# A change to a kernel

A Trainium2 kernel in Tile. Each change is traced through the code before it is run; then its result is given, and at the end why.

## The inputs

From the reference program:

~~~python
kernel_name = 'mk_conv_seq_d2_conv_nchw256_82dc86'
~~~

The reference program's inputs, by name, type and shape:

~~~text
x: float32 [2, 256, 64, 64]
L0_conv_conv_w: float32 [64, 256, 3, 3]
L0_conv_conv_b: float32 [64]
L0_conv_bn_gamma: float32 [64]
L0_conv_bn_beta: float32 [64]
L0_conv_bn_mean: float32 [64]
L0_conv_bn_var: float32 [64]
L0_conv_prelu_w: float32 [1]
L1_conv_g_w: float32 [128, 256]
L1_conv_g_b: float32 [128]
L1_conv_theta_w: float32 [128, 256]
L1_conv_theta_b: float32 [128]
L1_conv_phi_w: float32 [128, 256]
L1_conv_phi_b: float32 [128]
L1_conv_wf_w: float32 [1, 256]
L1_conv_wf_b: float32 [1]
L1_conv_wz_w: float32 [256, 128]
L1_conv_wz_b: float32 [256]
L1_conv_bn_gamma: float32 [256]
L1_conv_bn_beta: float32 [256]
L1_conv_bn_mean: float32 [256]
L1_conv_bn_var: float32 [256]
~~~

## The kernel

This version passes the check below. Parts that the changes do not touch are left out, as marked.

~~~python
from contextlib import ExitStack
import concourse.bass as bass
from concourse import mybir
from concourse.bass import ds, ts
from concourse.masks import make_identity
from concourse._compat import with_exitstack
F32 = mybir.dt.float32
BF16 = mybir.dt.bfloat16
I32 = mybir.dt.int32
U32 = mybir.dt.uint32
I16 = mybir.dt.int16
AF = mybir.ActivationFunctionType
ALU = mybir.AluOpType
AX = mybir.AxisListType
PSUM = bass.MemoryType.PSUM
DRAM = bass.MemoryType.DRAM
P = 128
HW = 64
N = HW * HW
CB = 512
# ... lines 21 to 23 left out
CR = 64
CI = 128
G = 2
# ... lines 27 to 29 left out
UN = 2 * CB
NU = N // UN
# ... lines 32 to 35 left out
CG = CI + 3
CS = 2 * CI + 1
TH = 16
NR = 16
# ... lines 40 to 58 left out
class Task:
    def __init__(self, cost, fn, rank, after, lat, take, free, tie):
        self.cost, self.fn, self.rank, self.lat, self.tie = cost, fn, rank, lat, tie
        self.take, self.free = take, free
# ... lines 63 to 65 left out
        self.after = after
class Ring:
    def __init__(self, n):
        self.n, self.holds = n, []
    def hold(self):
        return Hold(self)
# ... lines 72 to 74 left out
class Plan:
    LAG, OWN = 0.2, 0.06
    def __init__(self):
        self.free = {e: 0.0 for e in "PDAGS"}
        self.open = {e: [] for e in "PDAGS"}
        self.count, self.now, self.left = 0, 0.0, 0
    def task(self, cost, fn, rank=0, after=(), lat=0.0, take=None, free=None, **engines):
        self.count += 1
        t = Task(cost, fn, rank, tuple(after), lat, take, free, self.count)
        self.left += 1
        for d in t.after:
            if d.end is None:
                d.users.append(t)
                t.waits += 1
        if not t.waits:
            self.offer(t)
        return t
    def gate(self):
        t = self.task({"S": 0.0}, lambda: None, -99, [Task(0, None, 0, (), 0, None, None, 0)])
        return t
    def let_go(self, t, after):
        t.after = tuple(after)
        for d in t.after:
            if d.end is None:
                d.users.append(t)
# ... lines 100 to 103 left out
    def offer(self, t):
        for e in t.cost:
            t.ready[e] = max(
                [0.0 if t.after else self.now] + [d.end + d.lat + ((0.0 if e == "P" else self.OWN) if d.engine == e else self.LAG) for d in t.after]
            )
            self.open[e].append(t)
    def begin(self, t, e):
        at = max(t.ready[e], self.free[e])
        if t.take:
            r = t.take.ring
# ... lines 114 to 130 left out
    def run(self, until=lambda: False):
        while self.left and not until():
# ... lines 133 to 141 left out
            if t.take:
                t.take.ring.holds.append(t.take)
            if t.free:
                for h in t.free:
                    h.freed = t.end + t.lat
# ... lines 147 to 155 left out
def sparse_path(ctx: ExitStack, tc, a, out, rows_i):
# ... lines 157 to 162 left out
    room = ctx.enter_context(tc.tile_pool(name="room", bufs=1))
    work = ctx.enter_context(tc.tile_pool(name="work", bufs=2))
# ... lines 165 to 169 left out
    wu = one.tile([P, CT * 15, CR], F32, name="wu", tag="wu")
# ... lines 171 to 177 left out
    for b in range(B):
# ... lines 179 to 184 left out
        xs.append(x_sb)
# ... lines 186 to 201 left out
    wb = tp[:, 2].rearrange("p (d o) -> p d o", d=2)
    wc = tp[:, 3].rearrange("p (k o) -> p k o", k=CT)
    def weights():
# ... lines 205 to 211 left out
        for d in range(2):
            nc.vector.tensor_copy(wb[:, d], vci[:, 2 + d : 3 + d].to_broadcast([P, CI]))
        for kc in range(CT):
            nc.vector.tensor_copy(wc[:, kc], b1[:, kc : kc + 1].to_broadcast([P, CI]))
    def weight_products():
        pw = ps_av.tile([P, 2, CT + 1], F32, name="pw", tag="av")
        for kc in range(CT):
            nc.tensor.matmul(pw[:, 0, kc : kc + 1], lhsT=ph_sb[:, ts(kc, P)], rhs=vci[:, 3:4], start=True, stop=True)
            nc.tensor.matmul(pw[:, 1, kc : kc + 1], lhsT=th_sb[:, ts(kc, P)], rhs=vci[:, 2:3], start=True, stop=True)
        nc.tensor.matmul(pw[:, 0, CT : CT + 1], lhsT=wb[:, 0], rhs=vci[:, 0:1], start=True, stop=False)
        nc.tensor.matmul(pw[:, 0, CT : CT + 1], lhsT=wb[:, 1], rhs=vci[:, 1:2], start=False, stop=True)
        nc.vector.tensor_copy(gw_sb[:, :, CI], pw[:, 0, 0:CT])
        nc.vector.tensor_copy(gw_sb[:, :, CI + 1], pw[:, 0, 0:CT])
        nc.vector.tensor_copy(gw_sb[:, :, CI + 2], pw[:, 1, 0:CT])
        nc.vector.tensor_add(gb_sb[:, CI : CI + 1], pw[:, 0, CT : CT + 1], vci[:, 4:5])
        nc.vector.memset(gb_sb[:, CI + 1 : CG], 0.0)
    def weight_biases():
        pc = ps_av.tile([P, CG], F32, name="pc", tag="av")
# ... lines 230 to 240 stand in the diff
    w5 = w_sb.rearrange("p k (y x) o -> p k y x o", x=3)
    def tap_sums():
        for kc in range(CT):
            u, v = us[:, 0, kc], us[:, 1, kc]
            nc.vector.tensor_add(v, w5[:, kc, :, 0], w5[:, kc, :, 2])
            nc.vector.tensor_add(u, v, w5[:, kc, :, 1])
            nc.vector.tensor_sub(v, v, w5[:, kc, :, 1])
        nc.vector.tensor_scalar_mul(us, us, 0.5)
    def taps(j, kc, dy):
        return us[:, j - 1, kc, dy] if j in (1, 2) else w5[:, kc, dy, j - j // 2]
    vs = [{}, {}]
    def pair_of(b, j):
        if j not in vs[b]:
            vs[b][j] = room.tile([P, CT, HW, HH], F32, name=f"v{j}_{b}", tag=f"S{j}")
        return vs[b][j]
    def combine(b, part, on, rank, after):
# ... lines 257 to 267 left out
        def inner(j, kc):
            v = pair_of(b, j)[:, kc, r0:r1]
            if j == 1:
                engine.tensor_tensor(out=v, in0=x0[:, kc], in1=x1[:, kc], op=ALU.add)
            else:
                engine.tensor_tensor(out=v, in0=x1[:, kc], in1=x0[:, kc], op=ALU.subtract)
        done = {}
        for j, fn, cost in ((0, outer, (0.87, 1.37)), (3, outer, (0.87, 1.37)), (1, inner, (0.67, 1.05)), (2, inner, (0.67, 1.05))):
            for kc in range(CT):
                c = {on: cost[on == "G"]}
                done[j, kc] = plan.task(c, lambda fn=fn, j=j, kc=kc: fn(j, kc), rank, after(kc))
        return done
    def conv(b, parts, rank, ready):
        got_e = {}
        def e_of():
            if not got_e:
                got_e[0] = room.tile([P, NCB, CB], F32, name=f"e_{b}", tag=f"S{4 + b}")
# ... lines 285 to 288 left out
        def taps_of(jp, g, n, j, dy):
# ... lines 290 to 292 left out
            for kc in range(CT):
                for h in range(2):
                    r = R * (2 * jp + h)
                    r0, r1 = max(r, 1 - dy), min(r + R, HW + 1 - dy)
                    nc.tensor.matmul(
                        d[jp, g][ts(h, CR), n, (r0 - r) * HH : (r1 - r) * HH],
# ... lines 299 to 303 left out
        def scaled(jp):
            c = d[jp, "c"] = work.tile([P, 2, R * HH], F32, name=f"c_{b}_{jp}", tag="wa")
            nc.scalar.activation(c[:, 0], d[jp, "in"][:, 0], AF.Identity, bias=b0, scale=s0)
            nc.scalar.activation(c[:, 1], d[jp, "in"][:, 1], AF.Identity, scale=s0)
        def outer(jp):
            c, ps = d[jp, "c"], d[jp, "out"]
            y = d[jp, "y"] = work.tile([P, R * HH, 2], F32, name=f"y_{b}_{jp}", tag="wb")
            nc.vector.scalar_tensor_tensor(y[:, :, 0], ps[:, 0], s0, c[:, 0], ALU.mult, ALU.add)
            nc.vector.scalar_tensor_tensor(y[:, :, 1], ps[:, 1], ns0, c[:, 0], ALU.mult, ALU.add)
        def into_e(jp):
# ... lines 314 to 319 left out
            nc.vector.scalar_tensor_tensor(e_of()[:, jp], y, 0.0, t, ALU.max, ALU.add)
        def across(jp, h):
            nc.sync.dma_start(out=e_of()[ts(1 - h, CR), NCB // 2 + jp], in_=e_of()[ts(h, CR), jp])
        for jp in range(NCB // 2):
# ... lines 324 to 327 left out
            for g, js in order:
                h = holds[g] = ring_av.hold()
                for n, j in enumerate(js):
                    for dy in (1, 0, 2):
                        after = [ready, *(parts[jp][j, kc] for kc in range(CT))] if dy == 1 else []
                        if n or dy != 1:
                            after.append(t)
                        t = plan.task(
                            {"P": 0.92}, lambda jp=jp, g=g, n=n, j=j, dy=dy: taps_of(jp, g, n, j, dy), rank, after,
                            take=h if (n, dy) == (0, 1) else None,
                        )
                        all_pe.append(t)
                ends[g] = t
            hc, hy = ring_y.hold(), ring_b.hold()
            t = plan.task({"A": 1.05}, lambda jp=jp: scaled(jp), rank - 30, [ends["in"], ready], take=hc, free=[holds["in"]])
            t = plan.task({"D": 0.96}, lambda jp=jp: outer(jp), rank - 30, [t, ends["out"]], take=hy, free=[holds["out"]])
            t = plan.task({"D": 2.05}, lambda jp=jp: into_e(jp), rank - 30, [t], free=[hc, hy])
            there.append(t)
            copied.append([plan.task({"S": 0.1}, lambda jp=jp, h=h: across(jp, h), rank - 30, [t], lat=2.6) for h in range(2)])
        return e_of, all_pe, there, copied
    def thresholds(b, e_of, there, rank):
        et = dram.tile([N, CR], F32, name=f"et_{b}")
        ev = et.rearrange("(j d p) c -> j p d c", d=4, p=P)
        d = {}
        both = {"thr": None, "nthr": None, "lim": None}
        def turned(jp):
            e = e_of()
            ps = d[jp, "ps"] = ps_sim.tile([P, 2, 4, P], F32, name=f"tr_{b}_{jp}", tag="sim")
            for i in range(4):
                for h in range(2):
                    nc.tensor.transpose(ps[:, h, i, 0:CR], e[ts(h, CR), jp, ts(i, P)], ident[ts(h, CR), ts(h, CR)])
        def copied(jp):
            es = d[jp, "es"] = work.tile([P, 2, 4, CR], F32, name=f"es_{b}_{jp}", tag="wa")
            nc.scalar.copy(es, d[jp, "ps"][:, :, :, 0:CR])
# ... lines 362 to 377 stand in the diff
            lim = both["lim"][:, ts(jp, 8)]
            nc.vector.tensor_scalar(lim, c, 1.5 * SLACK_REL, 1.0 + 1.5 * SLACK, ALU.mult, ALU.add)
        limited, saved = [], []
        for jp in range(NCB // 2):
# ... lines 382 to 391 stand in the diff
        for h in range(2):
            nc.tensor.matmul(ps[:, ts(h, CB)], lhsT=lhs(h), rhs=e[ts(h, CR), q], start=True, stop=True)
        return ps
    def survey(b, e_of, both, there, copied, limited, accs, rank, ready):
        d, got_s = {}, {}
        def shared():
            if not got_s:
                got_s["over"] = small.tile([P, NT, NU], F32, name=f"over_{b}", tag="over")
                nc.vector.memset(got_s["over"], 0.0)
                got_s["top"] = one.tile([P, NT, 8], F32, name=f"top_{b}", tag="m8")
                nc.vector.memset(got_s["top"], -3.0e38)
                nc.vector.memset(got_s["top"][:, :, 0], 3.0e38)
                got_s["col"] = small.tile([P, NT], F32, name=f"col_{b}", tag="col")
                nc.vector.memset(got_s["col"][:, 0 : NT // NU], -3.0e38)
        first = plan.task({"D": 0.3}, shared, rank - 1, [ready])
# ... lines 407 to 416 stand in the diff
        def rows_over(i, q):
            ps = d.pop((i, q))
            nc.scalar.activation(
                ps, ps, AF.Relu, bias=both["nthr"][:, i : i + 1], accum_out=got_s["over"][:, i, q : q + 1]
            )
        def row_top(i, q):
            nc.vector.max(got_s["top"][:, i], d.pop((i, q)))
            nc.vector.memset(both["lim"][:, i : i + 1], 0.0)
        def own_row(e, i, q):
            (row_top if e == "D" else rows_over)(i, q)
        def turned(q, g, acc):
            ps = d["turn", q, g] = ps_av.tile([P, 4, P], F32, name=f"ct_{b}_{q}_{g}", tag="av")
            for k in range(4):
                nc.tensor.transpose(ps[:, k], acc[:, ts(4 * g + k, P)], ident)
        def column_top(q, g):
            nc.vector.tensor_reduce(got_s["col"][:, ds(8 * q + 4 * g, 4)], d["turn", q, g], AX.X, ALU.max)
        rest, turns, pes = [first], {}, []
        n = 0
        def one_unit(i, q):
            nonlocal n
            n += 1
            r = rank + n / 100.0
            h = ring_sim.hold()
            t = plan.task(
                {"P": 0.87}, lambda: product(i, q), r, [there[q], there[i // 8], *copied[i // 8], first], take=h
            )
            pes.append(t)
            if q == i // 8:
                rest.append(plan.task({"D": 1.3, "A": 1.21}, lambda e: own_row(e, i, q), r, [t, limited[i // 8]], free=[h]))
# ... lines 446 to 455 stand in the diff
        for q in range(1, NU):
            steps = [(i, q) for i in range(8 * q)]
            own = [(i, q - 1) for i in range(8 * (q - 1), 8 * q)]
            for k, s in enumerate(steps):
                one_unit(*s)
            acc = accs[q % len(accs)]
            turns[q] = []
            for g in range(2):
                h = ring_av.hold()
                t = plan.task({"P": 0.5}, lambda q=q, g=g, acc=acc: turned(q, g, acc), rank - 1, [chain[q]], take=h)
                turns[q].append(t)
                rest.append(plan.task({"D": 0.7}, lambda q=q, g=g: column_top(q, g), rank - 1, [t], free=[h]))
            for s in own:
# ... lines 469 to 471 left out
        def listing():
# ... lines 473 to 475 left out
            nc.vector.tensor_reduce(flag, over, AX.X, ALU.add)
            nc.vector.tensor_tensor(flag, flag, both["lim"], ALU.is_gt)
            nc.vector.tensor_tensor(top, top, thr[:, :, None].to_broadcast([P, NT, 8]), ALU.is_gt)
            nc.vector.tensor_reduce(more, top, AX.X, ALU.add)
# ... lines 480 to 484 left out
    def listed(b, et, flag_of, saved, flagged, got, rank, free_mask, free_ec):
# ... lines 486 to 492 left out
        def places():
            flag, pp = flag_of(), d["pp"]
            keep = d["keep"] = small.tile([NT, P], BF16, name=f"keep_{b}", tag="keep")
            nc.vector.tensor_scalar(keep, pp[0:NT, 2], -1.0, 2.0, ALU.mult, ALU.add)
            run = small.tile([P, NT], F32, name=f"run_{b}", tag="run")
            nc.vector.tensor_tensor_scan(run, onesq[:, 0:NT], pp[:, 1, 0:NT], 0.0, ALU.mult, ALU.add)
# ... lines 499 to 504 left out
            for k in range(2, KB):
                nc.vector.scalar_tensor_tensor(hi, pos, float(k * P), hi, ALU.is_ge, ALU.add)
            lo = d["lo"] = small.tile([P, NT], F32, name=f"lo_{b}", tag="lo")
            nc.vector.scalar_tensor_tensor(lo, hi, -float(P), pos, ALU.mult, ALU.add)
            off = small.tile([P, NT], F32, name=f"off_{b}", tag="off")
            nc.vector.tensor_scalar(off, flag, -float(2 * N), float(2 * N), ALU.mult, ALU.add)
# ... lines 511 to 548 left out
        def indices():
# ... lines 550 to 552 left out
            nc.vector.scalar_tensor_tensor(row, lst[:, 0], float(P), lst[:, 1], ALU.mult, ALU.add)
            idx = d["idx"] = small.tile([P, KB], U32, name=f"idx_{b}", tag="idx")
            nc.vector.tensor_copy(idx, row)
        def fetch_e(k):
            if k == 0:
                d["eb"] = work.tile([P, KB, 2, CR], F32, name=f"eb_{b}", tag="wb")
# ... lines 559 to 569 left out
        def twice():
            nc.scalar.copy(d["eb"][:, :, 1], d["eb"][:, :, 0])
# ... lines 572 to 575 left out
        def e_columns():
            ec = got["ec"] = one.tile([P, KB, P], F32, name=f"ec_{b}", tag="ec")
            nc.scalar.copy(ec, d["pe"])
# ... lines 579 to 582 left out
        h, hj, hb, he = ring_av.hold(), ring_av.hold(), ring_b.hold(), ring_av.hold()
        t = T({"P": 0.9}, counts, rank, [flagged], take=h)
        pl = T({"D": 3.0}, places, rank, [t], free=[h])
        k_out = T({"S": 0.1}, keep_out, rank, [pl], lat=2.4)
        masked = T({"S": 0.1}, keep_in, rank, [k_out, *free_mask], lat=6.0)
        mms = []
        for g in range(8):
            t = T({"D": 0.68}, lambda g=g: low_places(g), rank, [pl] + mms[g - 2 : g - 1])
            mms.append(T({"P": 0.15}, lambda g=g: numbers(g), rank, [t] + mms[-1:], take=None if g else hj))
        ix = T({"D": 0.5}, indices, rank, [mms[-1]], free=[hj])
        fe = [T({"G": 1.28}, lambda k=k: fetch_e(k), rank, [ix, *saved], lat=2.6, take=None if k else hb) for k in range(KB)]
        fx = [T({"G": 1.28}, lambda k=k: fetch_x(k), rank, [fe[-1], flagged], lat=2.8) for k in range(KB)]
        t = T({"A": 0.45}, twice, rank, fe)
        t = T({"P": 0.5}, turned, rank, [t], take=he, free=[hb])
        ecs = T({"A": 0.6}, e_columns, rank, [t, *free_ec], free=[he])
        xbs_ready = [T({"A": 0.5}, lambda k=k: x_scaled(k), rank + 5, [fx[k]]) for k in range(KB)]
        return ecs, xbs_ready, masked, mms
    def doubled(b, got, masked, raw, rank):
        def part(ct, q):
            xq = xs[b][:, ct, ts(q, UN)]
            nc.gpsimd.tensor_tensor(out=xq, in0=xq, in1=got["mask"][:, ts(q, UN)], op=ALU.mult)
# ... lines 604 to 608 left out
    def rows(b, e_of, got, ecs, rank, free_z):
        d, nbs = {}, {}
        zs = got["zs"] = {}
        def product(k, q):
            d[k, q] = unit(b, e_of(), f"rw{k}", lambda h: got["ec"][ts(h, CR), k], q)
        def copied(k, q):
            if k not in zs:
                zs[k] = room.tile([P, N], F32, name=f"z_{b}_{k}", tag=f"S{k or 4 * b}")
# ... lines 617 to 619 left out
            nc.scalar.copy(zs[k][:, ts(q, UN)], d.pop((k, q)))
        def top(k, q):
            nc.vector.max(d["mq"][:, k, ts(q, 8)], zs[k][:, ts(q, UN)])
        def threshold(k):
            m8 = d["m8"]
            nc.vector.max(m8[:, k], d["mq"][:, k])
            z8 = small.tile([P, 8], F32, name=f"z8_{b}_{k}", tag="z8", bufs=2)
            nc.vector.tensor_scalar(z8, m8[:, k], m8[:, k, 0:1], None, ALU.subtract)
            cs = small.tile([P, 8], F32, name=f"cs_{b}_{k}", tag="cs", bufs=2)
            nc.vector.tensor_tensor_scan(cs, onesq[:, 0:8], z8, -1.0, ALU.mult, ALU.add)
            nc.vector.tensor_mul(cs, cs, invk)
            tau = small.tile([P, 1], F32, name=f"tau_{b}_{k}", tag="tau", bufs=2)
            nc.vector.tensor_reduce(tau, cs, AX.X, ALU.max)
            nc.vector.tensor_tensor(left[:, b, 1 + k : 2 + k], z8[:, 7:8], tau, ALU.is_gt)
            nb = small.tile([P, 1], F32, name=f"nb_{b}_{k}", tag="nb", bufs=4)
            nc.vector.scalar_tensor_tensor(nb, tau, -1.0, m8[:, k, 0:1], ALU.mult, ALU.subtract)
            nbs[k] = nb
        def relu(e, k, q):
            z = zs[k][:, ts(q, UN)]
# ... lines 639 to 645 stand in the diff
            for q in range(NU):
                r = rank + (k * NU + q) / 100.0
                h = ring_sim.hold()
                t = plan.task({"P": 0.87}, lambda k=k, q=q: product(k, q), r, [ecs], take=h)
                pes.append(t)
                t = plan.task({"A": 1.02}, lambda k=k, q=q: copied(k, q), r, [t, *free_z(k)], free=[h])
# ... lines 652 to 658 stand in the diff
        def product(j, ct, k):
            if k == 0:
                pss[j, ct] = ps_av.tile([P, CB], F32, name=f"av_{b}_{j}_{ct}", tag="av")
            nc.tensor.matmul(
                pss[j, ct], lhsT=got["xb"][:, k, ts(ct, P)], rhs=got["zs"][k][:, ts(j, CB)],
                start=(k == 0), stop=(k == KB - 1),
            )
        def into(j, ct):
            dst = xs[b][:, ct, ts(j, CB)]
            nc.vector.scalar_tensor_tensor(dst, pss.pop((j, ct)), b1[:, ct : ct + 1], dst, ALU.add, ALU.add)
        pes = []
        for j in range(NCB):
            for ct in range(CT):
                h = ring_av.hold()
                for k in range(KB):
                    after = [done[k, j // 2], xb_ready[k]] + ([t] if k else [])
                    t = plan.task(
                        {"P": 0.87}, lambda j=j, ct=ct, k=k: product(j, ct, k), rank + (2 * j + ct) / 100.0, after,
                        take=None if k else h,
                    )
                    pes.append(t)
                last[j, ct] = plan.task({"D": 0.75}, lambda j=j, ct=ct: into(j, ct), rank, [t, halves[j // 2, ct]], free=[h])
        return last, pes
    def project(b, ga_of, last, rank):
        projected, d = {}, {}
# ... lines 684 to 695 left out
        for m0 in range(0, NT, 3):
            m1 = min(m0 + 3, NT)
            h = ring_av.hold()
            after = [last[j, ct] for j in range(m0 // 4, (m1 - 1) // 4 + 1) for ct in range(CT)]
            t = plan.task({"P": 0.44 * (m1 - m0)}, lambda m0=m0, m1=m1: product(m0, m1), rank, after, take=h)
            t = plan.task({"D": 0.57}, lambda m0=m0, m1=m1: out_of(m0, m1), rank, [t], free=[h])
            for m in range(m0, m1):
                projected[m] = t
        return projected
# ... lines 705 to 724 left out
    def as_row(name, column, t0, nt, rank, after):
# ... lines 726 to 730 left out
        def copied():
            row = work.tile([NT, P], F32, name=f"row_{name}_{t0}", tag="wb")
            nc.scalar.copy(row[0:nt], d["pt"][0:nt])
            d["row"] = row
        def stored():
            nc.sync.dma_start(out=rd.rearrange("o (t p) -> (o t) p", p=P), in_=d["row"][0:nt])
        h, hr = ring_av.hold(), ring_b.hold()
        t = plan.task({"P": 0.15}, turned, rank, after, take=h)
        t = plan.task({"A": 0.25}, copied, rank, [t], take=hr, free=[h])
        return rd, plan.task({"S": 0.1}, stored, rank, [t], lat=2.2, free=[hr])
    def spread(name, column, dst, t0, nt, rank, after):
# ... lines 742 to 744 left out
        return plan.task({"S": 0.1}, go, rank, [t], lat=2.27 + nt * 0.1)
    def finish(b, cols, scaled, engine, rank, after, free):
        ov = out[b].rearrange("(k p) n -> p k n", p=P)
        d = {}
        def scale():
            d["y"] = work.tile([P, CB], F32, name=f"yT_{b}_{cols.start}", tag="wa")
# ... lines 751 to 755 left out
        def last(ct):
            xc = xs[b][:, ct, cols]
            nc.vector.scalar_tensor_tensor(xc, d["z"][:, ct], s1[:, ct : ct + 1], xc, ALU.mult, ALU.add)
        def out_of(ct):
            nc.sync.dma_start(out=ov[:, ct, cols], in_=xs[b][:, ct, cols])
        hy, hz = ring_y.hold(), ring_sim.hold()
        t = plan.task({engine: 0.65 if engine == "D" else 0.55}, scale, rank, after, take=hy, free=[free])
        ps = []
        for ct in range(CT):
            last_one = ct == CT - 1
            t = plan.task({"P": 0.92}, lambda ct=ct: product(ct), rank, [t], take=None if ct else hz, free=[hy] if last_one else [])
            ps.append(t)
        for ct in range(CT):
            t = plan.task({"D": 0.75}, lambda ct=ct: last(ct), rank, [ps[ct]], free=[hz] if ct == CT - 1 else [])
            plan.task({"S": 0.05}, lambda ct=ct: out_of(ct), 50, [t])
    class Ranked:
# ... lines 772 to 775 left out
        def keys(self):
# ... lines 777 to 796 left out
            self.tb = dram.tile([R * P + 1, CS], F32, name=f"tb_{b}")
        def first(self):
            zero = work.tile([1, CS], F32, name=f"zero_{self.b}", tag="wb")
# ... lines 800 to 805 left out
        def above(self, t, on_act):
# ... lines 807 to 809 left out
            for d, (c0, c1) in enumerate(((0, t * P), (t * P, n))):
                if c0 == c1:
                    continue
                if on_act:
                    nc.scalar.activation(
                        self.junk[:, 0, c0:c1], kb[:, c0:c1], AF.Sign, scale=STEEP,
                        bias=self.bound[:, d, t : t + 1], accum_out=cnt[:, t, 3 + d : 4 + d],
                    )
                else:
                    nc.vector.tensor_scalar(
                        self.junk[:, 1, c0:c1], kb[:, c0:c1], self.key[:, t : t + 1], None,
                        (ALU.is_ge, ALU.is_gt)[d], ALU.add, accum_out=cnt[:, t, d : d + 1],
                    )
            if on_act:
                self.on_act.append(t)
# ... lines 825 to 833 left out
        def place(self, t0):
# ... lines 835 to 840 left out
            nc.vector.tensor_reduce(rk[:, 0], cnt[:, :, 0:3], AX.X, ALU.add)
            nc.vector.tensor_reduce(rk[:, 1], cnt[:, :, 3:5], AX.X, ALU.add)
            nc.vector.scalar_tensor_tensor(self.rank[:, ds(t0, 4)], rk[:, 1], 0.5, rk[:, 0], ALU.mult, ALU.add)
# ... lines 844 to 855 left out
        def load(self):
            b, R = self.b, self.R
            sv = self.sg.rearrange("(p t) c -> p t c", p=P)
            self.tab = [self.at(f"tab{h}", [P, TH, CS], F32) for h in range(R // TH)]
            for h in range(R // TH):
                nc.sync.dma_start(out=self.tab[h][:, :, 0 : CI + 2], in_=sv[:, ts(h, TH)])
# ... lines 862 to 864 left out
        def products(self, h):
# ... lines 866 to 869 left out
            nc.vector.tensor_copy(self.kr[:, ts(h, TH)], tab[:, :, CI + 1])
            nc.vector.tensor_mul(
                tab[:, :, CI + 1 : CS], tab[:, :, 0:CI], tab[:, :, CI : CI + 1].to_broadcast([P, TH, CI])
            )
        def sums(self, t0, t1):
            at = lambda t: self.tab[t // TH][:, t % TH]
            for t in range(max(1, t0), t1):
                nc.vector.tensor_add(at(t), at(t), at(t - 1))
        def before(self):
            self.po = ps_av.tile([P, CB], F32, name=f"po_{self.b}", tag="av")
            nc.tensor.matmul(self.po[:, 0:CS], lhsT=tri, rhs=self.tab[-1][:, TH - 1], start=True, stop=True)
        def raised(self, h):
            nc.vector.tensor_add(
                self.tab[h], self.tab[h], self.po[:, None, 0:CS].to_broadcast([P, TH, CS])
            )
        def stored(self, h):
            tv = self.tb[1 : self.R * P + 1].rearrange("(p t) c -> p t c", p=P)
            nc.sync.dma_start(out=tv[:, ts(h, TH)], in_=self.tab[h])
        def limits(self):
            self.lim = small.tile([P, 2], F32, name=f"lims_{self.b}", tag=f"lims{self.b}")
            nc.vector.tensor_scalar_mul(self.lim[:, 0:1], self.kr[:, 0:1], -1.0)
            nc.vector.memset(self.lim[0:1, 0:1], -3.0e38)
            nc.vector.tensor_scalar_mul(self.lim[:, 1:2], self.nxt, -1.0)
            self.oh, self.pk = {}, {}
            self.k = small.tile([P, NT], U32, name=f"k_{self.b}", tag=f"k{self.b}")
        def segments(self, i, a):
            oh = self.oh[i] = work.tile([P, CB], F32, name=f"oh_{self.b}_{i}", tag="wb")
# ... lines 897 to 906 left out
        def counts(self, i):
            b, R, pk = self.b, self.R, self.pk[i]
            above = small.tile([P, 8, R], BF16, name=f"above_{b}_{i}", tag="ohh")
            na = self.a[:, 1, ts(i, 8), None].to_broadcast([P, 8, R])
            nc.vector.tensor_tensor(above, pk[:, :, 0:R], na, ALU.is_gt)
            kf = small.tile([P, 8], F32, name=f"kf_{b}_{i}", tag="kf", bufs=2)
            nc.vector.tensor_reduce(kf, above, AX.X, ALU.add)
            nc.vector.tensor_tensor(self.k[:, ts(i, 8)], kf, pk[:, :, R], ALU.add)
        def fetch(self, t):
            if t == 0:
                self.r = self.at("r", [P, TH, CS], F32)
            nc.gpsimd.indirect_dma_start(
                out=self.r[:, t % TH],
                out_offset=None,
                in_=self.tb,
                in_offset=bass.IndirectOffsetOnAxis(ap=self.k[:, t : t + 1], axis=0),
# ... lines 923 to 934 stand in the diff
            def turned(t):
                if t % 4 == 0:
                    d["ps"] = ps_av.tile([P, 4, P], F32, name=f"yr_{b}_{i}", tag="av")
                nc.tensor.transpose(d["ps"][:, t % 4], self.r[:, t % TH, 0:CI], ident)
            def scaled(yT):
                ps = d["ps"].rearrange("p t c -> p (t c)")
                if rest is None:
                    nc.scalar.activation(yT, ps, AF.Identity, scale=1.0 / N)
                else:
# ... lines 944 to 950 stand in the diff
                    self.fetch_task(t + TH, rank, [u])
            after = [u] + ([self.then["rests"][i // 2]] if rest else [])
            finish(b, ds(i * CB, CB), scaled, "A" if rest is None else "D", rank, after, h)
        def fetch_task(self, t, rank, after):
            self.fetched[t] = plan.task({"G": 1.27}, lambda: self.fetch(t), rank, after, lat=4.14)
        def begin(self, rank, after, ranked, chained, then, room):
            self.chained, self.then = chained, then
            k = plan.task({"D": 1.65}, self.keys, rank, after)
            hz = ring_b.hold()
            plan.task({"G": 0.2}, self.first, rank, [k], lat=2.3, take=hz, free=[hz])
            sp = spread(f"k{self.b}", lambda: self.key, lambda: self.kb, 0, self.R, rank, [k])
            n = self.R * P
            self.places_done, self.ranked, places = [], [], []
            for t in range(self.R):
                r = ranked + t / 100.0
                u = plan.task(
                    {"D": 0.25 + 0.00107 * n, "A": 0.66 + 0.00083 * n}, lambda e, t=t: self.above(t, e == "A"), r, [sp, *room]
                )
                self.ranked.append(u)
                places += [u, plan.task({"D": 0.36}, lambda t=t: self.ties(t), r + 0.02, [sp, *room])]
                if t % 4 == 3:
                    pl = plan.task({"D": 0.6}, lambda t=t: self.place(t - 3), ranked - 0.7, places)
                    for i in range(t - 3, t + 1):
                        self.places_done.append(plan.task({"G": 1.28}, lambda i=i: self.scatter(i), ranked, [pl], lat=2.3))
                    places = []
            self.chain()
        def chain(self):
            R, b, rk, H = self.R, self.b, self.chained, self.R // TH
            ld = plan.task({"S": 0.1}, self.load, rk, self.places_done, lat=8.45)
# ... lines 980 to 982 left out
            lims = plan.task({"D": 0.25}, self.limits, rk, [t])
            for i in range(R // 2):
                t = plan.task({"D": 0.87}, lambda i=i: self.sums(2 * i, 2 * i + 2), rk + 0.5, [t])
            h0 = ring_av.hold()
            po = plan.task({"P": 0.5}, self.before, rk, [t], take=h0)
            stored = []
            for h in range(H):
                t = plan.task({"D": 4.45}, lambda h=h: self.raised(h), rk, [po], free=[h0] if h == H - 1 else [])
                stored.append(plan.task({"S": 0.1}, lambda h=h: self.stored(h), rk, [t], lat=4.14))
            ks = []
            for i in range(NT // 4):
                ab, loaded, let = self.then["ab"](i)
                if i % 2 == 0:
                    hk = ring_av.hold()
                ho = ring_b.hold()
                s = plan.task({"D": 1.29}, lambda i=i, ab=ab: self.segments(i, ab()), rk + 0.3, [lims] + loaded + ([s] if i else []), take=ho, free=let)
                pk = plan.task({"P": 1.2}, lambda i=i: self.places(i), rk, [s] + ([pk] if i % 2 else []), take=None if i % 2 else hk, free=[ho])
                if i % 2:
                    ks.append(plan.task({"D": 1.0}, lambda i=i: self.counts(i // 2), rk + 0.2, [pk], free=[hk]))
            self.fetched = {}
            for t in range(TH):
                self.fetch_task(t, rk, stored + [ks[t // 8]])
            for i in range(NT // 4):
                self.taken(i, rk, self.then["rest"])
    T = plan.task
    got = [{}, {}]
    def there_at(us):
        return T({"S": 0.0}, lambda: None, -100, [], lat=us)
    x_there = [[there_at(5.6), there_at(7.6)] + [there_at(9.8 + 2.1 * i) for i in range(6)], [there_at(23.0 + 2.1 * i) for i in range(8)]]
    s0 = const.tile([P, 1], F32, name="s0")
    b0 = const.tile([P, 1], F32, name="b0")
    ns0 = const.tile([P, 1], F32, name="ns0")
    prelu = v0[:, 5:6]
    def scales():
        nc.vector.tensor_scalar_add(s0, v0[:, 4:5], EPS)
        nc.scalar.activation(s0, s0, AF.Sqrt)
# ... lines 1019 to 1033 left out
    def constants():
# ... lines 1035 to 1038 left out
        for t, n, by_partition in ((iota, P, False), (lane, 1, True)):
            i = work.tile([P, n], I32, name=f"count_{n}", tag="wb")
# ... lines 1041 to 1048 left out
    def part_of_0(part):
        after = lambda kc: [x_there[0][2 * part + kc]]
        done = combine(0, part, "D", -60 + part, after)
        return done
# ... lines 1053 to 1061 left out
    hw = ring_av.hold()
    w = T({"P": 1.5}, weight_products, -40, [w], take=hw, free=[hw])
    hw = ring_av.hold()
    weighed = T({"P": 1.0}, weight_biases, -40, [w], take=hw, free=[hw])
# ... lines 1066 to 1068 left out
    for part in range(len(PARTS)):
        parts1.append(combine(1, part, "G", -30, lambda kc, part=part: [x_there[1][2 * part + kc], *conv0]))
    accs0 = [xbs[:, d].rearrange("p k c -> p (k c)") for d in range(B)]
    flagged0, flag0, sv0 = survey(0, e0_of, both0, there0, copied0, limited0, accs0, -24, ready)
    ecs0, xb0, masked0, ohl0 = listed(0, et0, flag0, saved0, flagged0, got[0], LS, [weighed], [])
    e1_of, conv1, there1, copied1 = conv(1, parts1, CV1, no_wait)
    et1, both1, limited1, saved1 = thresholds(1, e1_of, there1, -26)
    done0, rw0 = rows(0, e0_of, got[0], ecs0, RW0, lambda k: conv1)
    halves0 = doubled(0, got[0], masked0, list(done0.values()), DB)
    flagged1, flag1, sv1 = survey(1, e1_of, both1, there1, copied1, limited1, accs0[1:], SV1, flagged0)
    ecs1, xb1, masked1, ohl1 = listed(1, et1, flag1, saved1, flagged1, got[1], LS, conv1, rw0)
    halves1 = doubled(1, got[1], masked1, [t for p in parts1 for t in p.values()], DB + 1)
    last0, at0 = attend(0, got[0], done0, halves0, xb0, A0)
    ga0 = []
    def ga0_of():
        if not ga0:
            ga0.append(room.tile([P, NT, CG], F32, name="ga_0", tag="S6"))
            r0.ga, r0.key = ga0[0], ga0[0][:, 0:NT, CI + 1]
        return ga0[0]
    projected0 = project(0, ga0_of, last0, G0)
    done1, rw1 = rows(1, e1_of, got[1], ecs1, RW1, lambda k: at0 if k else rw0 + sv0)
    last1, at1 = attend(1, got[1], done1, halves1, xb1, A1)
# ... lines 1091 to 1095 left out
    def at(b):
        def tile(name, shape, dtype):
            tag = rooms[b][name]
            return (room if tag[0] == "S" else one).tile(shape, dtype, name=f"{name}_{b}", tag=tag)
# ... lines 1100 to 1102 left out
    turn0 = T({"D": 0.3}, r0.turn, R0, all0)
    row0, row0_there = as_row("a0", lambda: ga0[0][:, :, CI + 2], 0, NT, R0 + 1, all0)
    ring_a = Ring(2)
    blocks = {}
    def a_of_0(i):
        hold = ring_a.hold()
# ... lines 1109 to 1111 left out
        t = plan.task({"S": 0.1}, go, CH0, [row0_there, *rw1] + blocks_on[-1:], lat=4.5, take=hold)
        blocks_on.append(t)
        return lambda: blocks[i], [t], [hold]
    blocks_on = []
    r0.begin(R0, [turn0], K0, CH0, {"ab": a_of_0, "rest": None}, rw1)
    ga1 = []
    r1 = Ranked(1, None, NR, at(1))
    def project1(m0):
        if not ga1:
            ga1.append(room.tile([P, NT, CG], F32, name="ga_1", tag="S4"))
            r1.ga, r1.key = ga1[0], ga1[0][:, 0:NR, CI + 1]
        return project_in(1, ga1[0], m0, min(m0 + 6, NT))
    projected = {}
    for m0 in range(0, NT, 6):
        early = m0 < 17
        rank = P1 if early else P2
        h, d = ring_sim.hold(), {}
        def product(m0=m0, d=d):
            d["out"] = project1(m0)
        after = attended if m0 == 0 else [projected[m0 - 1]]
        t = plan.task({"P": 0.37 * 2 * (min(m0 + 6, NT) - m0)}, product, rank, after, take=h)
        t = plan.task({"D": 0.9}, lambda d=d: d["out"](), rank, [t], free=[h])
        for m in range(m0, min(m0 + 6, NT)):
            projected[m] = t
    ab1 = []
    def ab1_of(m=None):
        if not ab1:
            ab1.append(room.tile([P, N], F32, name="ab_1", tag="S1"))
        return ab1[0]
    spread1 = [
        spread("a1", lambda: ga1[0][:, :, CI + 2], ab1_of, 8 * q, 8, SP1, [projected[8 * q + 7]]) for q in range(NU)
# ... lines 1143 to 1156 stand in the diff
            pys[q] = ps_sim.tile([P, UN], F32, name=f"py_{q}", tag="sim")
        for h in range(2):
            nc.tensor.matmul(
                pys[q][:, ts(h, CB)],
                lhsT=ga1[0][:, m, 0:CI],
                rhs=f[0][:, m % 4, ts(h, CB)],
                start=(m == NR),
                stop=(m == NT - 1),
            )
    def pair_rest(q):
        if not rests:
            rests.append(room.tile([P, N], F32, name="rest", tag="S5"))
        nc.scalar.activation(rests[0][:, ts(q, UN)], pys[q], AF.Identity, scale=1.0 / N)
    rest_tasks = []
    prev = []
# ... lines 1172 to 1180 stand in the diff
        R1, [projected[NR - 1]], K1, CH1,
        {
            "ab": lambda i: (lambda: ab1[0][:, ts(i, CB)], [spread1[i // 2], turn1], []),
            "rest": lambda i: rests[0][:, ts(i, CB)],
            "rests": rest_tasks,
        },
        attended,
    )
    plan.run()
    pf = ps_av.tile([1, B * (1 + KB)], F32, name="pf", tag="av")
    nc.tensor.matmul(
        pf, lhsT=onesq[:, 0:1], rhs=left.rearrange("p b k -> p (b k)"), start=True, stop=True
    )
    rows_f = small.tile([1, 1], F32, name="rows_f", tag="rows")
    nc.vector.tensor_reduce(rows_f, pf, AX.X, ALU.add)
# ... lines 1196 to 1211 left out
):
# ... lines 1213 to 1218 left out
    work = ctx.enter_context(tc.tile_pool(name="work", bufs=2))
# ... lines 1220 to 1223 left out
    w_sb = const.tile([P, CT, 9, 2, CR], F32, name="w_sb")
# ... lines 1225 to 1244 left out
    for b in range(B):
# ... lines 1246 to 1250 left out
        xs.append(x_sb)
# ... lines 1252 to 1293 left out
    def conv(b):
# ... lines 1295 to 1298 left out
        for j in range(NCB):
# ... lines 1300 to 1312 left out
            y = work.tile([P, CB], F32, name=f"y_{b}_{j}", tag="wa")
            nc.scalar.activation(y, ps, AF.Identity, bias=b0, scale=s0)
            t = work.tile([P, CB], F32, name=f"t_{b}_{j}", tag="wb")
            nc.vector.tensor_scalar(t, y, 0.0, prelu, ALU.min, ALU.mult)
            nc.vector.scalar_tensor_tensor(e[:, ts(j, CB)], y, 0.0, t, ALU.max, ALU.add)
        return e
    def transposed(b):
        xT = one.tile([P, NT, CT * P], F32, name=f"xT_{b}", tag="xT")
        for i in range(0, NT, 2):
# ... lines 1322 to 1325 left out
            nc.scalar.copy(
# ... lines 1327 to 1330 left out
    def similarity(b, e, i, copy):
        s = big.tile([P, N], F32, name=f"s_{b}_{i}", tag="big")
        for q in range(N // (2 * CB)):
            ps = ps_sim.tile([P, 2 * CB], F32, name=f"si_{b}_{i}_{q}", tag="sim")
            for h in range(2):
                nc.tensor.matmul(
                    ps[:, ts(h, CB)],
                    lhsT=e[h * CR : (h + 1) * CR, ts(i, P)],
                    rhs=e[h * CR : (h + 1) * CR, ds(2 * q * CB + h * CB, CB)],
# ... lines 1340 to 1342 left out
            copy(s[:, ts(q, 2 * CB)], ps)
        return s
    def threshold(b, g, z, m8):
# ... lines 1346 to 1349 left out
        for t in range(G):
            nc.vector.tensor_tensor_scan(cs[:, t, :], ones, z8[:, t, :], -1.0, ALU.mult, ALU.add)
        nc.vector.tensor_mul(cs, cs, invk)
        tau = small.tile([P, G], F32, name=f"tau_{b}_{g}", tag="tau")
        nc.vector.tensor_reduce(tau, cs, AX.X, ALU.max)
# ... lines 1355 to 1361 left out
        nc.vector.tensor_reduce(rows, pf, AX.X, ALU.add)
# ... lines 1363 to 1373 left out
    def search(b, g, z, ntau):
# ... lines 1375 to 1380 left out
        def tangent(at, root, f, tag):
# ... lines 1382 to 1384 left out
            for t in range(G):
                nc.scalar.activation(
                    ja, z[t], AF.Relu, bias=nat[:, t : t + 1], accum_out=f[:, t : t + 1]
                )
                nc.vector.tensor_scalar(
                    jb, z[t], at[:, t : t + 1], None, ALU.is_gt, ALU.add, accum_out=cnt[:, t : t + 1]
# ... lines 1391 to 1421 left out
    def layer0(b):
# ... lines 1423 to 1425 left out
        for g in range(NT // G + 1):
            if last is not None:
                z, ntau = last
                for t in range(G):
                    nc.scalar.activation(z[t], z[t], AF.Relu, bias=ntau[:, t : t + 1])
            if g < NT // G:
# ... lines 1432 to 1434 left out
                for t in range(G):
                    copy = nc.vector.tensor_copy if t == 0 else nc.scalar.copy
                    new.append(similarity(b, e, g * G + t, copy))
# ... lines 1438 to 1441 left out
                for t in range(G):
                    nc.scalar.activation(new[t], new[t], AF.Identity, bias=nm[:, t : t + 1])
# ... lines 1444 to 1449 left out
    def layer1(b):
# ... lines 1451 to 1454 left out
        for j in range(NCB):
# ... lines 1456 to 1460 left out
            nc.scalar.copy(ab[:, ts(j, CB)], ps)
# ... lines 1462 to 1473 left out
        for q in range(N // QB):
            py = ps_sim.tile([P, QB], F32, name=f"py_{b}_{q}", tag="sim")
            for m in range(NT):
                if m % 4 == 0:
                    f = big.tile([P, 4, QB], F32, name=f"f_{b}_{q}_{m}", tag="big")
                bm = ga[:, m, CI : CI + 1]
                if m % 2 == 0:
                    nc.scalar.activation(f[:, m % 4, :], ab[:, ts(q, QB)], AF.Relu, bias=bm)
                else:
                    nc.vector.tensor_scalar(f[:, m % 4, :], ab[:, ts(q, QB)], bm, 0.0, ALU.add, ALU.max)
# ... lines 1484 to 1491 left out
            for h in range(2):
                yT = work.tile([P, CB], F32, name=f"yT_{b}_{q}_{h}", tag="wa")
                nc.scalar.activation(yT, py[:, ts(h, CB)], AF.Identity, scale=1.0 / N)
                for ct in range(CT):
                    pz = ps_av.tile([P, CB], F32, name=f"pz_{b}_{q}_{h}_{ct}", tag="av")
                    nc.tensor.matmul(pz, lhsT=wz_sb[:, ts(ct, P)], rhs=yT, start=True, stop=True)
                    w = work.tile([P, CB], F32, name=f"w_{b}_{q}_{h}_{ct}", tag="wb")
                    nc.scalar.activation(
                        w, pz, AF.Identity, bias=b1[:, ct : ct + 1], scale=s1[:, ct : ct + 1]
# ... lines 1501 to 1507 left out
def kernel(**inputs):
# ... lines 1509 to 1520 left out
    host = {
        "x": x,
        "xt": x.transpose(0, 2, 1),
        "conv_w": a["L0_conv_conv_w"].transpose(1, 2, 3, 0).reshape(C, 9, CR),
# ... lines 1525 to 1544 left out
~~~

## The check

Each version is built for the chip and then run in the instruction-level simulator with its race detector on. The run must end, and the outputs must be finite and agree with the reference within bounds. A version can fail by a data race, a semaphore race, a deadlock, NaN or inf, wrong values, a read of memory that it has not written, or a refusal by the build. The simulator fills memory that was never written with NaN and refuses most reads of bytes that still belong to an earlier tile. Tile gives a tile its slot at its first write; tiles of one tag take their slots in the order in which the code first writes them, while other ready work may be reordered; a deadlock over slots is found when the kernel is built. The race detector takes semaphore waits and drains, with what follows from them, as order. Queue order serves between TensorE's matmuls and transposes, except in the row-tile case below; on another engine it does not order a compute instruction's write after an earlier compute instruction's read, whatever the distance. It also counts as data races, when nothing orders them, two engines on one PSUM bank and 32-partition quadrant, reads included; two matmuls from different row tiles of one tiling mode into one bank and quadrant; and two Pool instructions in which different Q7 cores both read or both write the same 16 partitions, the cores being counted from each operand's start partition. A wait on an engine's compute instruction covers its earlier compute instructions. Most reads of SBUF or PSUM bytes last written under another tensor's name are refused, padding included.

## Change 1, to the kernel above

~~~diff
--- before.py
+++ after.py
@@ -230,11 +230,9 @@
         for kc in range(CT):
             nc.tensor.matmul(pc, lhsT=wc[:, kc], rhs=gw_sb[:, kc], start=(kc == 0), stop=(kc == CT - 1))
         nc.vector.tensor_sub(gb_sb, gb_sb, pc)
-    GF = 1.3
-    DB, CV1, LS, RW0, SV1, RW1, A0, G0, A1, R0, K0, CH0, R1, K1, CH1, P1, P2, SP1, PY, PF = 4.1, 13.14, -28.45, -24.23, -16.81, -2.85, -11.8, -8.7, -13.85, 9.37, 10.75, 6.46, -27.1, -6.56, 6.67, 4.3, -7.93, -3.05, 16.05, -33.69
-    other = {"D": nc.vector, "G": nc.gpsimd}
+    DB, CV1, LS, RW0, SV1, RW1, A0, G0, A1, R0, K0, CH0, R1, K1, CH1, P1, P2, SP1, PY, PF = -22.4, 15.25, -17.17, -25.37, -0.16, 3.35, 5.43, 11.46, -1.08, 7.09, 18.01, -2.37, 0.66, -16.93, -24.24, 6.17, -20.12, 4.35, 8.71, -17.72
     plan = Plan()
-    ring_sim, ring_av, ring_y, ring_b = Ring(3), Ring(2), Ring(2), Ring(2)
+    ring_sim, ring_av, ring_y, ring_b, ring_f = Ring(3), Ring(2), Ring(2), Ring(2), Ring(4)
     def slot(j, h):
         return j // 2 if j % 2 == h else NCB // 2 + j // 2
     us = wu[:, CT * 9 :].rearrange("p (d k y) o -> p d k y o", d=2, k=CT)
@@ -362,16 +360,15 @@
         def stored(jp):
             for h in range(2):
                 nc.sync.dma_start(out=ev[2 * jp + h], in_=d[jp, "es"][:, h])
-        def squared(jp):
-            es = d[jp, "es"]
-            d[jp, "sq"] = work.tile([P, 2, 4, CR], F32, name=f"sq_{b}_{jp}", tag="wb")
-            nc.gpsimd.tensor_mul(d[jp, "sq"], es, es)
         def limits(jp):
             if jp == 0:
                 for n in ("d", "thr", "nthr", "lim"):
                     both[n] = small.tile([P, NT], F32, name=f"{n}_{b}", tag=n, bufs=2)
+            es = d[jp, "es"]
+            sq = work.tile([P, 2, 4, CR], F32, name=f"sq_{b}_{jp}", tag="wb")
+            nc.vector.tensor_mul(sq, es, es)
             c = both["d"][:, ts(jp, 8)]
-            nc.vector.tensor_reduce(c, d[jp, "sq"], AX.X, ALU.add)
+            nc.vector.tensor_reduce(c, sq, AX.X, ALU.add)
             thr = both["thr"][:, ts(jp, 8)]
             nc.vector.tensor_scalar(thr, c, 1.0 - SLACK_REL, -1.0 - SLACK, ALU.mult, ALU.add)
             nc.vector.tensor_scalar_mul(both["nthr"][:, ts(jp, 8)], thr, -1.0)
@@ -382,10 +379,9 @@
             hs, hy, hb = ring_sim.hold(), ring_y.hold(), ring_b.hold()
             t = plan.task({"P": 0.5}, lambda jp=jp: turned(jp), rank, [there[jp]], take=hs)
             t = plan.task({"A": 0.6}, lambda jp=jp: copied(jp), rank, [t], take=hy, free=[hs])
-            v = plan.task({"G": 1.1}, lambda jp=jp: squared(jp), rank, [t], take=hb)
-            u = plan.task({"D": 1.2}, lambda jp=jp: limits(jp), rank, [v], free=[hb])
+            u = plan.task({"D": 2.1}, lambda jp=jp: limits(jp), rank, [t], take=hb, free=[hb])
             limited.append(u)
-            saved.append(plan.task({"S": 0.2}, lambda jp=jp: stored(jp), rank, [t, v], lat=2.6, free=[hy]))
+            saved.append(plan.task({"S": 0.2}, lambda jp=jp: stored(jp), rank, [t, u], lat=2.6, free=[hy]))
         return et, both, limited, saved
     def unit(b, e, name, lhs, q):
         ps = ps_sim.tile([P, UN], F32, name=f"{name}_{b}_{q}", tag="sim")
@@ -407,10 +403,8 @@
         def product(i, q):
             e = e_of()
             d[i, q] = unit(b, e, f"sv{i}", lambda h: e[ts(h, CR), slot(i // 4, h), ts(i % 4, P)], q)
-        def columns(e, i, q, acc):
-            if e == "A":
-                nc.scalar.copy(acc, d[i, q])
-            elif i == 0:
+        def columns(i, q, acc):
+            if i == 0:
                 nc.vector.tensor_copy(acc, d[i, q])
             else:
                 nc.vector.tensor_tensor(out=acc, in0=d[i, q], in1=acc, op=ALU.max)
@@ -446,10 +440,7 @@
                 return
             acc = accs[q % len(accs)]
             before = [first] + (turns.get(q - len(accs), []) if i == 0 else [chain[q]])
-            if i:
-                u = plan.task({"D": 1.22}, lambda: columns("D", i, q, acc), r, [t, *before])
-            else:
-                u = plan.task({"D": 1.22, "A": 1.02}, lambda e: columns(e, i, q, acc), r, [t, *before])
+            u = plan.task({"D": 1.22}, lambda: columns(i, q, acc), r, [t, *before])
             chain[q] = u
             rest.append(plan.task({"A": 1.21}, lambda: rows_over(i, q), r, [u, limited[i // 8]], free=[h]))
         chain = {}
@@ -639,7 +630,7 @@
             if e == "A":
                 nc.scalar.activation(z, z, AF.Relu, bias=nbs[k])
             else:
-                other[e].tensor_scalar(z, z, nbs[k], 0.0, ALU.add, ALU.max)
+                nc.vector.tensor_scalar(z, z, nbs[k], 0.0, ALU.add, ALU.max)
         done, pes = {}, []
         for k in range(KB):
             tops = []
@@ -652,7 +643,7 @@
                 tops.append(plan.task({"D": 1.23}, lambda k=k, q=q: top(k, q), r, [t]))
             t = plan.task({"D": 1.4}, lambda k=k: threshold(k), rank - 0.2, tops)
             for q in range(NU):
-                done[k, q] = plan.task({"A": 1.16, "D": 0.8, "G": GF}, lambda e, k=k, q=q: relu(e, k, q), rank - 0.1, [t])
+                done[k, q] = plan.task({"A": 1.16, "D": 0.8}, lambda e, k=k, q=q: relu(e, k, q), rank - 0.1, [t])
         return done, pes
     def attend(b, got, done, halves, xb_ready, rank):
         pss, last = {}, {}
@@ -923,12 +914,8 @@
             )
         def taken(self, i, rank, rest=None):
             b, mine, d = self.b, range(4 * i, 4 * i + 4), {}
-            def scaled_sums(e, t):
+            def scaled_sums(t):
                 rt = self.r[:, t % TH]
-                if e == "G":
-                    nc.gpsimd.tensor_scalar_mul(rt[:, 0:CI], rt[:, 0:CI], self.a[:, 0, t : t + 1])
-                    nc.gpsimd.tensor_add(rt[:, 0:CI], rt[:, 0:CI], rt[:, CI + 1 : CS])
-                    return
                 nc.vector.scalar_tensor_tensor(
                     rt[:, 0:CI], rt[:, 0:CI], self.a[:, 0, t : t + 1], rt[:, CI + 1 : CS], ALU.mult, ALU.add
                 )
@@ -944,7 +931,7 @@
                     nc.vector.scalar_tensor_tensor(yT, ps, 1.0 / N, rest(i), ALU.mult, ALU.add)
             h = ring_av.hold()
             for t in mine:
-                u = plan.task({"D": 0.35, "G": 0.7 * GF}, lambda e, t=t: scaled_sums(e, t), rank, [self.fetched[t]])
+                u = plan.task({"D": 0.35}, lambda t=t: scaled_sums(t), rank, [self.fetched[t]])
                 u = plan.task({"P": 0.27}, lambda t=t: turned(t), rank, [u] + ([v] if t % 4 else []), take=None if t % 4 else h)
                 v = u
                 if t + TH < NT:
@@ -1143,14 +1130,12 @@
     ]
     rests = []
     f = []
-    def pair_f(e, q, m):
+    def pair_f(q, m):
         if not f:
             f.append(room.tile([P, 4, UN], F32, name="f", tag="S2"))
-        fm, am, bm = f[0][:, m % 4, :], ab1[0][:, ts(q, UN)], ga1[0][:, m, CI : CI + 1]
-        if e == "A":
-            nc.scalar.activation(fm, am, AF.Relu, bias=bm)
-        else:
-            nc.gpsimd.tensor_scalar(fm, am, bm, 0.0, ALU.add, ALU.max)
+        nc.scalar.activation(
+            f[0][:, m % 4, :], ab1[0][:, ts(q, UN)], AF.Relu, bias=ga1[0][:, m, CI : CI + 1]
+        )
     pys = {}
     def pair_py(q, m):
         if m == NR:
@@ -1172,9 +1157,10 @@
     for q in range(NU):
         hq = ring_sim.hold()
         for m in range(NR, NT):
-            t = plan.task({"A": 1.14, "G": GF}, lambda e, q=q, m=m: pair_f(e, q, m), PF, [spread1[q], projected[m]] + prev[-4:-3])
-            u = plan.task({"P": 1.9}, lambda q=q, m=m: pair_py(q, m), PY, [t] + ([] if m == NR else [u]), take=hq if m == NR else None)
-            prev.append(u)
+            hf = ring_f.hold()
+            t = plan.task({"A": 1.14}, lambda q=q, m=m: pair_f(q, m), PF, [spread1[q], projected[m]] + prev, take=hf)
+            prev = [t]
+            u = plan.task({"P": 1.9}, lambda q=q, m=m: pair_py(q, m), PY, [t] + ([] if m == NR else [u]), take=hq if m == NR else None, free=[hf])
         rest_tasks.append(plan.task({"A": 0.95}, lambda q=q: pair_rest(q), PF - 1, [u, *r0.ranked], free=[hq]))
     turn1 = plan.task({"D": 0.3}, r1.turn, R1 + 3, [projected[NT - 1]])
     r1.begin(
~~~

### Trace

1. The hunks, in order.
- H1: new ranks; `GF` and `other` removed; `ring_f = Ring(4)` added.
- H2, H3: the square of `es` (tag `wa`) into `sq` (tag `wb`) moves from GpSimd into `limits` on VectorE; `limits` takes and frees `hb`; `stored` waits on `[t, u]`.
- H4, H5: the first copy into `acc` from a `sim` PSUM tile is VectorE only.
- H6, H7: `relu` on `zs[k]` loses its GpSimd form.
- H8, H9: `scaled_sums` on `self.r` loses its GpSimd form.
- H10: `pair_f` writes `f` (tag `S2`) on ScalarE only.
- H11: `pair_f` is chained on the previous `pair_f` and takes a `ring_f` hold that `pair_py` frees.

2. What a plan order means. `plan.run()` calls each task's `fn` while the kernel is traced, so ranks set the program order. Semaphores are Tile's, drawn from each tile's accesses in that order. No hand-placed wait is removed in any hunk. A missing plan edge can therefore show as a read traced before its write, as a slot cycle, or as wrong values from an early overwrite, and seldom as a race.

3. H2, H3, with NCB = 8 and jp = 0..3. `copied(jp)` writes `es` [128, 2, 4, 64]. `limits(jp)` follows `[t]`, the copy, so `d[jp, "es"]` exists. `nc.vector.tensor_mul(sq, es, es)` has two fp32 SBUF inputs, both from partition 0, and writes all of `sq` before `tensor_reduce(c, sq, ...)` yields 8 columns `ts(jp, 8)`: 0..7 for jp = 0, 24..31 for jp = 3. The write and the only read of `sq` are inside one task, so `take=hb, free=[hb]` matches its life; `run` appends the hold before it sets `h.freed`. Can `es` lose its `wa` slot early? `hy` is freed by `stored`, which now follows `u`, the other reader. Closed by `[t, u]`.

4. H4, H5. `tensor_copy(acc, d[i, q])` reads PSUM on VectorE, a legal operand. `rows_over(i, q)` rewrites the same two banks on ScalarE and is traced after `[u, ...]`; it pops the tile only after `columns` has used it. The Trainium skill, "PSUM — Partial Sum Buffer", counts any two engines on one bank and quadrant as a collision; here the write follows the read on one tile, so Tile places a wait. The call `columns(i, q, acc)` is now a lambda without `e` with a one-engine cost, the form of every single-engine task.

5. H6 to H9. `relu` keeps two engines and its `lambda e`; `other` and `GF` have no printed use left. `scaled_sums(t)` is one `scalar_tensor_tensor`: output columns 0..127, second input columns 129..256 of CS = 257, disjoint, value a·x + y as in the removed pair. It follows `self.fetched[t]`. The refetch into row `t % 16` follows `turned(t)` through `[u]`. Nothing is opened here.

6. H10, H11 by hand. NT = 32, NR = 16, so m = 16..31, q = 0..3, 64 steps n = 16q + m − 16, and the slice is `m % 4` = n % 4.
- Old edge: `prev[-4:-3]`, step n waits on `pair_py` of step n − 4.
- New: `prev = [t]` chains the `pair_f` tasks, so holds are taken in order n = 0, 1, 2, ...
- n = 0..3 take four holds, slices 0..3. n = 4 needs a fifth hold. The `pair_py` chain `[t] + [u]` frees in order inside a q, so hold 0 goes first and slice 0 has been read.
- n = 16 (q = 1, m = 16): outstanding holds are 12..15; the first freed is 12, slice 0. Correct.
- n = 17: `pair_py(1, 16)` has no edge to `pair_py(0, 29)`. Could hold 16 be freed before hold 13, letting `pair_f` 17 overwrite slice 1 early? Both have rank PY; `pair_py(0, 29)` is ready directly after step 12 on TensorE, while step 16 waits for `pair_f` 16 (1.14 plus lag) and a `ring_sim` hold, and has the later tie. Step 13 runs first. At the next choice 14 and 16 are both ready with equal rank, and the tie number of 14 is lower. Even if 16 were taken then, 13 is already read; if the ring took any free hold, 16 would free a hold letting 18 write slice 2, which needs 14.
- The rule in `begin` (lines 114 to 130) and the selection in `run` (133 to 141) are left out, so whether the ring waits on the hold n − 4 or on any free hold is not shown.
- n = 63: slice 3, `stop=(m == NT - 1)`, then `pair_rest(3)` frees `hq`.
The printed lines show a ring of depth 4 over four slices, taken and freed in order.

7. Can H11 block the plan? `pair_f` needs `hf`, freed by `pair_py`, which at m = 16 needs a `ring_sim` hold, freed by `pair_rest(q)` after `r0.ranked`. With `Ring(3)`, `pair_py` for q = 0..2 could hold all three until `r0.ranked` ends. `above` depends on `spread` (`ring_av`, `ring_b`) and `rw1`. `pair_f` follows `projected[m]`, whose first task follows `attended`, which lies after `rw1`. `r0.ranked` thus needs no later `sim` hold on the printed lines. `project1` needs `sim` holds: `pair_f(0, m)` needs `projected` up to 31 before q = 1 begins, so only one `hq` is out while projection runs. No cycle appears.

8. H1, the ranks, against tags of one slot in `room`. `f` takes `S2` after `v2_0`, `v2_1` and `z_b_2`. `pair_f` follows `projected[m]`, hence `attended`, hence all products reading `zs` of batch 1. `ab_1` (`S1`) follows `projected[8q + 7]` likewise. `z_0_k` follows `conv1`, the last readers of `v_1`; `z_1_k` follows `at0` or `rw0 + sv0`. `rest` (`S5`, earlier `e_1`) follows `pair_py`. These are edges, independent of rank. The `rooms` table (lines 1091 to 1095) is left out, so the tags of `tab`, `r`, `junk` and `kb` cannot be checked. DB drops to −22.4: `doubled` multiplies `xs[b]` in place, after `masked` and `raw`; for b = 1 `raw` is all `parts1`, the reads of x by `combine`. For b = 0 the mask itself derives from the convolution. `free_mask` is `conv1` for batch 1; lines 511 to 548 that place the mask are left out.

9. Neighbours. With the GpSimd square, relu, scaled sums and `pair_f` gone, the Pool queue keeps `combine`, `doubled` and DMAs, among others; the printed compute operands span 128 partitions from 0, so cores keep their own partitions. Space is unchanged: `sq` has the same shape and tag.

10. Weighing. No step yields a fault certain on every schedule. The possible ones, by order of meeting, are a slot cycle at build from the new ranks over tags not shown (step 8), and wrong values from an early overwrite of an `f` slice at a q boundary (step 6). The riskiest new access is `pair_f` writing `f[0][:, m % 4, :]` without the direct edge; it is closed by `take=hf` on `Ring(4)` with `free=[hf]` on `pair_py`, and the chain `prev = [t]`. The version is expected to pass.

Verdict before the run: it passes the check (chance of passing: 80 in 100).

### Result

The version read memory that it had not written, or went out of bounds.

~~~text
RuntimeError: Attempt to read data for sbuf tensor k_1_3446 (id: 274) accessed memory that's uninitialized
~~~

## Trying a fix

The tile `k_1` is the U32 index tile [P, NT] of batch 1, made in `limits`; 3446 and id 274 only identify it. Task `counts(i)` writes columns 8i..8i+7, and `fetch(t)` reads column t as DMA offsets. Fetches 0..15 wait on `ks[t // 8]`, so on `ks[0]` and `ks[1]`. In `taken`, `self.fetch_task(t + TH, rank, [u])` reads columns 16..31 and waits only on the transpose of row t. Nothing puts `counts(2)` and `counts(3)` first. The new rank line of H1 likely set it off: SP1 rises to 4.35 and CH1 falls to -24.24, so the spreads for blocks 4..7 lag behind the refetches. Each refetch needs edge `ks[(t + TH) // 8]`. Another set of ranks would only hide the gap. The patch covers both batches.

~~~diff
--- before.py
+++ after.py
@@ -936,5 +936,5 @@
                 v = u
                 if t + TH < NT:
-                    self.fetch_task(t + TH, rank, [u])
+                    self.fetch_task(t + TH, rank, [u, self.ks[(t + TH) // 8]])
             after = [u] + ([self.then["rests"][i // 2]] if rest else [])
             finish(b, ds(i * CB, CB), scaled, "A" if rest is None else "D", rank, after, h)
@@ -977,5 +977,5 @@
                 t = plan.task({"D": 4.45}, lambda h=h: self.raised(h), rk, [po], free=[h0] if h == H - 1 else [])
                 stored.append(plan.task({"S": 0.1}, lambda h=h: self.stored(h), rk, [t], lat=4.14))
-            ks = []
+            ks = self.ks = []
             for i in range(NT // 4):
                 ab, loaded, let = self.then["ab"](i)
~~~

All four `ks` tasks exist before `taken` runs, and indices 2 and 3 now cover columns 16..31, so every fetch is traced after its `counts`. No `counts` task depends on a fetch, so the edge closes no cycle of tasks; a `ring_av` hold is taken by `turned` only after its fetch. The remaining risk is a second fault behind this one, from the new ranks over left-out tags or from a shifted plan order. Passing is likelier than not. Chance of passing: 80 in 100.

The patched version passed the check.

The run confirms that the added edge removes the unwritten read in this plan; the patched version was not run on a chip. The patch cures the fault: under any ranks the writes of columns 16 to 31 now come before the fetches that read them. It gives up only a refetch emitted ahead of its own `counts`, which was never valid. The part played by SP1 and CH1 stays a guess at left-out selection lines, and no hunk was tested alone.

## Why change 1 failed

The rule comes from the code: `plan.run()` emits tasks in plan order, so a read with no edge can be emitted before its write, and Tile then has no writer to wait on. The kernel before the change has the same gap and was protected only by plan timing.

On a chip the gather would take whatever bytes the slot held as row indices, and the Trainium skill, "Debugging Trainium Hangs", gives a read or write at an invalid address as the likely cause of an aborted DMA.

The trace in hindsight. Step 5 stood on the faulty line: "The refetch into row `t % 16` follows `turned(t)` through `[u]`. Nothing is opened here." It checked the destination `self.r` and left the index operand `self.k` unchecked. Setting the printed `stored + [ks[t // 8]]` beside `[u]` alone would have shown the gap.

Step 2 named this kind of failure, "a read traced before its write", but step 8 tested the new ranks only against `room` tags and `doubled`, and never visited `chain`. Whether these ranks expose the gap depends on selection lines in `run` that are left out; the gap itself was printed and belonged first in step 10. The expectation in step 10 that the version would pass was false.

The two faults that step 10 listed, a slot cycle and an early overwrite of `f`, were not met: the patched version keeps the same ranks and `ring_f`, and passed. That pass speaks for its own plan only: the closing sentence of step 6, "taken and freed in order", and the word "closed" in step 10 claim more than the printed lines show, since at a q boundary the order rests on the left-out lines of `begin` and `run`.

To carry over. When a change alters the ranks or engines of a planner that sets emission order, check every task's operands, unchanged tasks and gather-index tiles included, for an edge, direct or through other tasks, to the task that writes those exact columns. Check the later trips that are queued from a second call site as well as the first ones.
